# Transformer layer with causal rotary attention and shared plus routed experts

A Trainium2 kernel in raw Bass, and a series of changes to it. Each change is traced through the code, then its result is given.

`project` makes rotated queries and keys, split into three bf16 parts, and values; `attend` runs causal attention over units of one batch and four heads and writes the heads to DRAM. `feed` handles eight blocks of 512 tokens: the tensor engine runs one block's shared expert (`gate`, `up`, `turn_hidden`, `down`) interleaved with the next block's front part, which normalises, routes and places its tokens. `gpsimd` scatters each token's record into its expert's region of `scratch["rows"]` and its partial sum into `scratch["sums"]`, and fills the rows after each region's last token with `tail_row`. Then 39 slots of 128 rows are loaded, transposed through `front_ps`, run through the expert that owns the slot, added to their sums, normalised and scattered to `out`. The engines run their own queues, and counting semaphores order every buffer that passes between them.

## The inputs

The reference program's inputs, by name, type and shape:

~~~text
L0_attn_x: float32 [4, 1024, 256]
L0_attn_Wq: float32 [256, 256]
L0_attn_Wk: float32 [256, 256]
L0_attn_Wv: float32 [256, 256]
L0_attn_Wo: float32 [256, 256]
L0_ffn_ln_w: float32 [256]
L0_ffn_ln_b: float32 [256]
L0_ffn_router_w: float32 [256, 8]
L0_ffn_gate_w: float32 [8, 256, 512]
L0_ffn_up_w: float32 [8, 256, 512]
L0_ffn_down_w: float32 [8, 512, 256]
L0_ffn_sh_gate: float32 [256, 512]
L0_ffn_sh_up: float32 [256, 512]
L0_ffn_sh_down: float32 [512, 256]
~~~

## The kernel

This version passes the check below. Parts that the changes do not touch are left out, as marked.

~~~python
from contextlib import ExitStack
import itertools
import concourse.bass as bass
from concourse import mybir
import numpy as np
F32 = mybir.dt.float32
BF16 = mybir.dt.bfloat16
I32 = mybir.dt.int32
ALU = mybir.AluOpType
ACT = mybir.ActivationFunctionType
X = mybir.AxisListType.X
P = 128
BATCH, SEQ, D = 4, 1024, 256
HEADS = 16
DK = D // HEADS
TOKENS = BATCH * SEQ
DC = D // P
BLOCK = 512
BT = BLOCK // P
BLOCKS = TOKENS // BLOCK
TILES = TOKENS // P
SEQ_TILES = SEQ // P
GROUP = 4
GROUPS = HEADS // GROUP
UNITS = BATCH * GROUPS
GD = GROUP * DK
THETA = 10000.0
EPS = 1e-5
NEG = -3.0e38
PARTS = 3
K_PART = [0, 0, 1, 1, 0, 2]
Q_PART = [0, 1, 0, 1, 2, 0]
ROWS = DK * len(K_PART)
ROWS_MAX = ROWS + PARTS
EXPERTS = 8
INNER = 512
IC = INNER // P
REGION = TOKENS + P
SLOTS = TILES + EXPERTS - 1
RECORD = D + 16
def wait(eng, semaphore, value):
    if not isinstance(value, int) or value > 0:
        eng.wait_ge(semaphore, value)
def stand(eng, marker):
    eng.sem_inc(marker, 1)
class Bufs:
    def __init__(self, nc, ctx):
        self.nc, self.ctx = nc, ctx
    def sb(self, name, shape, dtype=F32):
        return self.ctx.enter_context(self.nc.sbuf_tensor(name, shape, dtype))
    def ps(self, name, shape, dtype=F32):
        return self.ctx.enter_context(self.nc.psum_tensor(name, shape, dtype))
    def sem(self, name):
        return self.ctx.enter_context(self.nc.semaphore(name))
def project(nc, io, keep, scratch):
    v_all = keep["v_all"]
    PAIRS = 2 * BLOCKS
    RING = 4
    with ExitStack() as ctx:
# ... lines 60 to 84 left out
        def _(sp):
            def load_x(i):
                sp.dma_start(x_t[:, i], x_cols[:, :, i * BLOCK:(i + 1) * BLOCK]).then_inc(x_loaded[i], 16)
            def store(k):
                i, which = k // 2, k % 2
                batch, odd = i // 2, i % 2
                sp.wait_ge(low_ready, k + 1)
                for g in range(GROUPS):
                    dst = scratch["qk"][which][batch * GROUPS + g].rearrange("n (e r) t -> n e r t", e=2)
                    sp.dma_start(dst[:, :, :, odd * BLOCK:(odd + 1) * BLOCK].rearrange("n e r t -> r n e t"),
                                 parts[g * 32:(g + 1) * 32, k % RING]).then_inc(stored[k % RING], 16)
            load_x(0)
            sp.dma_start(w_qk[:, 0], io["Wq"].rearrange("(c p) o -> p c o", p=P)).then_inc(wq_in, 16)
            sp.dma_start(tables[:, 0], io["tables"][:, 0]).then_inc(tables_in[0], 16)
            sp.dma_start(w_v[:], io["Wv"].rearrange("(c p) o -> p c o", p=P)).then_inc(wv_in, 16)
            sp.dma_start(w_qk[:, 1], io["Wk"].rearrange("(c p) o -> p c o", p=P)).then_inc(wk_in, 16)
            load_x(1)
            sp.dma_start(tables[:, 1], io["tables"][:, 1]).then_inc(tables_in[1], 16)
            sp.dma_start(keep["wo_t"][:], io["Wo"].rearrange("(c p) o -> p c o", p=P)).then_inc(wo_in, 16)
            for i in range(2, BLOCKS):
                load_x(i)
            for k in range(PAIRS):
                store(k)
            sp.wait_ge(wo_in, 16)
            for r in range(RING):
                sp.wait_ge(stored[r], 16 * GROUPS * PAIRS // RING)
        @block.tensor
        def _(pe):
            def pair(k):
                i, which = k // 2, k % 2
                wait(pe, qk_read, k - 1)
                for e in range(2):
                    for c in range(DC):
                        last = nc.tensor.matmul(qk_ps[:, k % 2, e], w_qk[:, which, c, e * P:(e + 1) * P],
                                                x_t[:, i, c], start=(c == 0), stop=(c == DC - 1))
                last.then_inc(qk_done, 1)
            def values(k):
                i, half = k // 2, k % 2
                wait(pe, v_kept, k - 1)
                for t in range(2):
                    for c in range(DC):
                        at = (2 * half + t) * P
                        last = nc.tensor.matmul(v_ps[:, k % 2, t], x_t[:, i, c, at:at + P], w_v[:, c],
                                                start=(c == 0), stop=(c == DC - 1))
                last.then_inc(v_done, 1)
            for i in range(BLOCKS):
                pe.wait_ge(x_loaded[i], 16)
                if i == 0:
                    pe.wait_ge(wq_in, 16)
                pair(2 * i)
                if i == 0:
                    pe.wait_ge(wv_in, 16)
                values(2 * i)
                if i == 0:
                    pe.wait_ge(wk_in, 16)
                pair(2 * i + 1)
                values(2 * i + 1)
        @block.scalar
        def _(act):
            def high(k):
                act.wait_ge(rot_ready, k + 1)
                wait(act, stored[k % RING], 16 * GROUPS * (k // RING))
                nc.scalar.copy(parts[:, k % RING, 0], rot[:, k % 2]).then_inc(high_ready, 1)
            def mid(k):
                act.wait_ge(rest_ready, k + 1)
                nc.scalar.copy(parts[:, k % RING, 1], rest[:, k % 2]).then_inc(mid_ready, 1)
            def keep_v(k):
                i, half = k // 2, k % 2
                batch, odd = i // 2, i % 2
                act.wait_ge(v_done, k + 1)
                dst = v_all[:, batch * GROUPS:(batch + 1) * GROUPS, odd * BT + 2 * half:odd * BT + 2 * half + 2]
                nc.scalar.copy(dst.rearrange("p g t e -> p t g e"),
                               v_ps[:, k % 2].rearrange("p t (g e) -> p t g e", g=GROUPS)).then_inc(v_kept, 1)
            for k in range(PAIRS):
                high(k)
                keep_v(k)
                mid(k)
# ... lines 162 to 195 left out
        def _(pool):
            nc.gpsimd.memset(keep["ident"][:], 0.0).then_inc(ident_half, 1)
            pool.wait_ge(ident_half, 1)
            nc.gpsimd.affine_select(out=keep["ident"][:], in_=keep["ident"][:], compare_op=ALU.not_equal, fill=1.0,
                                    base=0, pattern=[[-1, P]], channel_multiplier=1).then_inc(ident_made, 1)
            for k in range(PAIRS):
                pool.wait_ge(high_ready, k + 1)
                wait(pool, low_ready, k - 1)
                nc.gpsimd.tensor_tensor(rest[:, k % 2], rot[:, k % 2], parts[:, k % RING, 0],
                                        ALU.subtract).then_inc(rest_ready, 1)
# ... lines 206 to 217 left out
class Unit:
    RING = 3
    def __init__(self, i, slot, turn):
        self.i, self.slot, self.turn = i, slot, turn
# ... lines 222 to 236 left out
OWN_STEPS = 8
# ... lines 238 to 256 left out
def attend(nc, io, keep, scratch):
    ident, v_all = keep["ident"], keep["v_all"]
    RING = Unit.RING
    steps, pieces, places, EARLY = attend_plan()
    STEPS, PIECES = len(steps), len(pieces)
    DIAGONAL = [s for s, (c, mt, _) in enumerate(steps) if mt >= BT * c]
    STACK_DMAS = 2 * len(K_PART)
    PER_TURN = EXPERTS // ((UNITS - 4) // RING)
    with ExitStack() as ctx:
# ... lines 266 to 297 left out
        def _(sp):
            def load(u):
                if not u.exists():
                    return
                wait(sp, scores_done, 2 * STEPS * (u.i - 2))
                for stack, part, src in ((k_stack, K_PART, scratch["qk"][1]), (q_stack, Q_PART, scratch["qk"][0])):
                    for e, n in enumerate(part):
                        sp.dma_start(stack[e * DK:(e + 1) * DK, u.slot].rearrange("d h t -> d (h t)"),
                                     src[u.i, n].rearrange("(d h) t -> d (h t)", h=GROUP)).then_inc(loaded[u.slot], 16)
            def send_neg(u):
                if not u.exists():
                    return
                sp.wait_ge(neg_split, 4 * (u.i + 1))
                for n in range(PARTS):
                    dst = q_stack[ROWS + n:ROWS + n + 1, u.slot]
                    sp.dma_start(dst.rearrange("o h (t c) -> o (h t) c", c=P),
                                 neg_parts[:, n]).then_inc(neg_loaded, 16)
            def store_heads(u, c):
                if isinstance(u.i, int) and u.i < 0:
                    return
                sp.wait_ge(normed, 2 * u.i + c + 1)
                sp.dma_start(scratch["heads"][u.i, c],
                             heads_out[:, c].rearrange("p t h d -> p (t h d)")).then_inc(heads_stored[c], 16)
            def step(u):
                load(u.ahead(2))
                store_heads(u.ahead(-1), 1)
                store_heads(u, 0)
                send_neg(u.ahead(1))
            load(Unit.number(0))
            sp.wait_ge(loaded[0], 16 * STACK_DMAS)
            load(Unit.number(1))
            send_neg(Unit.number(0))
            each_unit(sp, step)
            store_heads(Unit.number(UNITS - 1), 1)
            for c in range(2):
                sp.wait_ge(heads_stored[c], 16 * UNITS)
# ... lines 334 to 402 left out
            def step(u):
                for s in range(STEPS):
                    behind = u if s else u.ahead(-1)
                    ahead = u.ahead(1) if s < OWN_STEPS else u.ahead(2)
                    if s == 2:
                        turn_out(u.ahead(-1), 1)
                    if s == 6:
                        turn_out(u, 0)
                    if s == 9:
                        turn_max(u.ahead(1))
                    score(u, s, 0)
                    find_max(ahead, places[3 * s])
                    score(u, s, 1)
                    find_max(ahead, places[3 * s + 1])
                    times_v(behind, (s - 1) % STEPS)
                    find_max(ahead, places[3 * s + 2])
# ... lines 419 to 428 left out
        def _(act):
# ... lines 430 to 436 left out
            def copy_out(u, c):
                if isinstance(u.i, int) and u.i < 0:
                    return
                act.wait_ge(pv_done, STEPS * u.i + (BT if c == 0 else STEPS))
                wait(act, out_turned, 2 * u.i + c - 1)
                nc.scalar.copy(out_t[:, c], out_ps[:]).then_inc(out_copied, 1)
            def negate(u):
                if not u.exists():
# ... lines 445 to 456 left out
            def step(u):
                for s in range(STEPS):
                    if s == 1:
                        copy_out(u.ahead(-1), 1)
                    if s == 5:
                        copy_out(u, 0)
                    if s == 8:
                        load_weights(u)
                    if s == 9:
                        negate(u.ahead(1))
                    exp(u, s)
# ... lines 468 to 471 left out
        def _(dve):
            def reduce(u, which):
                if not u.exists():
                    return
                for n in which:
# ... lines 477 to 480 left out
                    nc.vector.tensor_reduce(maxima[:, u.slot, chunk, h0:h0 + heads, t],
                                            max_ps[:, n % 2, :heads * keys].rearrange("p (h k) -> p h k", h=heads),
                                            X, ALU.max).then_inc(piece_reduced, 1)
            def combine(u):
                if not u.exists():
                    return
                dve.wait_ge(piece_reduced, PIECES * (u.i + 1))
                both = maxima[:, u.slot, :, :, BT:]
                nc.vector.tensor_tensor(both[:, 0], both[:, 0], both[:, 1], ALU.max).then_inc(combined, 1)
            def normalise(u, c):
                if isinstance(u.i, int) and u.i < 0:
# ... lines 492 to 501 left out
            def step(u):
                for s in range(STEPS):
                    if s == 3:
                        normalise(u.ahead(-1), 1)
                    if s == 7:
                        normalise(u, 0)
                    if s == OWN_STEPS:
                        combine(u.ahead(1))
                    for slot in range(3 * s, 3 * s + 3):
                        reduce(u.ahead(1) if s < OWN_STEPS else u.ahead(2), places[slot])
# ... lines 512 to 555 left out
            def step(u):
                for s in range(STEPS):
                    if s in DIAGONAL:
                        drop_later_keys(u, s)
                    if s == 8:
                        group_v(u.ahead(1))
                    if s == 9:
                        split_neg(u.ahead(1))
# ... lines 564 to 567 left out
def by_batch(eng, step):
    step(0)
    with eng.Fori(1, BATCH - 1) as batch:
        step(batch)
    step(BATCH - 1)
def feed(nc, io, keep, scratch, out):
    ident, wo_t, gate_w, up_w, down_w = keep["ident"], keep["wo_t"], keep["gate"], keep["up"], keep["down"]
    ROW_RING, SUM_RING, CONSTS = 3, 3, 14
    with ExitStack() as ctx:
# ... lines 577 to 634 left out
        rows = b.sb("rows_in", [P, ROW_RING, RECORD])
        sums = b.sb("sums_in", [P, SUM_RING, D])
        rows_t = b.sb("rows_t", [P, 2, D])
        target_i = b.sb("target_i", [P, 2], I32)
        final = b.sb("final", [P, 2, D])
        slot_stats = b.sb("slot_stats", [P, 6])
        slot_moments = b.sb("slot_moments", [P, 2, 2])
        slot_var = b.sb("slot_var", [P, 1])
        slot_rstd = b.sb("slot_rstd", [P, 2])
        front_ps = b.ps("front_ps", [P, DC, BLOCK])
        gate_ps = b.ps("gate_ps", [P, 2, INNER])
        up_ps = b.ps("up_ps", [P, 2, INNER])
        hidden_ps = b.ps("hidden_ps", [P, INNER])
        down_ps = b.ps("down_ps", [P, D])
        ffn_in, small_in = b.sem("ffn_in"), b.sem("small_in")
        res_in = [b.sem("res_in0"), b.sem("res_in1")]
        heads_in = [b.sem("heads_in0"), b.sem("heads_in1")]
        const_step, vec_const = b.sem("const_step"), b.sem("vec_const")
        heads_turned, heads_t_kept = b.sem("heads_turned"), b.sem("heads_t_kept")
        wo_done, x1_made, xf_made = b.sem("wo_done"), b.sem("x1_made"), b.sem("xf_made")
        xf_turned, xf_t_kept = b.sem("xf_turned"), b.sem("xf_t_kept")
        routed, chosen_made, ranked, placed = (
            b.sem("routed"), b.sem("chosen_made"), b.sem("ranked"), b.sem("placed"))
        moments_made, rstd_made = b.sem("moments_made"), b.sem("rstd_made")
        pool_step = b.sem("pool_step")
        top_made, tanh_made, score_made, row_made, token_made = (
            b.sem("top_made"), b.sem("tanh_made"), b.sem("score_made"), b.sem("row_made"), b.sem("token_made"))
        rows_scattered = [b.sem("rows_scattered0"), b.sem("rows_scattered1")]
        sums_scattered = [b.sem("sums_scattered0"), b.sem("sums_scattered1")]
        row_tails_set, sum_tails_set = b.sem("row_tails_set"), b.sem("sum_tails_set")
        table_step, tables_made, tail_made = b.sem("table_step"), b.sem("tables_made"), b.sem("tail_made")
        rows_in = [b.sem(f"rows_in{r}") for r in range(ROW_RING)]
        sums_in = [b.sem(f"sums_in{r}") for r in range(SUM_RING)]
        rows_turned, rows_t_kept = b.sem("rows_turned"), b.sem("rows_t_kept")
        targets_made, slot_stats_made, slot_moments_made = (
            b.sem("targets_made"), b.sem("slot_stats_made"), b.sem("slot_moments_made"))
        slot_var_made, slot_rstd_made, final_made = (
            b.sem("slot_var_made"), b.sem("slot_rstd_made"), b.sem("final_made"))
        out_stored = [b.sem("out_stored0"), b.sem("out_stored1")]
        front_step = b.sem("front_step")
        gate_done, up_done, silu_made, hidden_made = (
            b.sem("gate_done"), b.sem("up_done"), b.sem("silu_made"), b.sem("hidden_made"))
        hidden_turned, hidden_t_kept, down_done, added = (
            b.sem("hidden_turned"), b.sem("hidden_t_kept"), b.sem("down_done"), b.sem("added"))
        block = ctx.enter_context(nc.Block())
        x_blocks = io["x"].rearrange("(n t p) d -> n p t d", t=BT, p=P)
        dve_stood, pool_stood = b.sem("dve_stood"), b.sem("pool_stood")
        VEC_STEPS = 16
        @block.sync
        def _(sp):
            def load(i, batch, odd):
                wait(sp, xf_made, i - 1)
                wait(sp, heads_turned, i - 1)
                sp.dma_start(res[:, odd], x_blocks[i]).then_inc(res_in[odd], 16)
                for g in range(GROUPS):
                    sp.dma_start(heads[:, odd, :, g], scratch["heads"][batch * GROUPS + g, odd].rearrange(
                        "p (t e) -> p t e", t=BT)).then_inc(heads_in[odd], 16)
            load(0, 0, 0)
            sp.dma_start(sh_gate[:], io["sh_gate"].rearrange("(c p) n -> p c n", p=P)).then_inc(ffn_in, 16)
            sp.dma_start(sh_up[:], io["sh_up"].rearrange("(c p) n -> p c n", p=P)).then_inc(ffn_in, 16)
            sp.dma_start(sh_down[:], io["sh_down"].rearrange("(c p) n -> p c n", p=P)).then_inc(ffn_in, 16)
            for e in range(EXPERTS):
                sp.dma_start(keep["down"][:, e], io["down_w"][e].rearrange("(c p) n -> p c n", p=P)).then_inc(
                    keep["down_in"], 16)
            def step(batch):
                load(2 * batch + 1, batch, 1)
                if not (isinstance(batch, int) and batch == BATCH - 1):
                    load(2 * batch + 2, batch + 1, 0)
            by_batch(sp, step)
            def load_rows(j):
                if j >= SLOTS:
                    return
                if j >= ROW_RING:
                    sp.wait_ge(rows_turned, j - ROW_RING + 1)
                    sp.wait_ge(targets_made, j - ROW_RING + 1)
                start = sp.value_load(source_i[0:1, j:j + 1], min_val=0, max_val=EXPERTS * REGION - P)
                sp.dma_start(rows[:, j % ROW_RING], scratch["rows"][bass.ds(start, P)]).then_inc(
                    rows_in[j % ROW_RING], 16)
            def load_sums(j):
                if j >= SLOTS:
                    return
                if j >= SUM_RING:
                    sp.wait_ge(added, TILES + j - SUM_RING + 1)
                start = sp.value_load(source_i[0:1, j:j + 1], min_val=0, max_val=EXPERTS * REGION - P)
                sp.dma_start(sums[:, j % SUM_RING], scratch["sums"][bass.ds(start, P)]).then_inc(
                    sums_in[j % SUM_RING], 16)
            sp.wait_ge(tables_made, 1)
            sp.wait_ge(row_tails_set, 16 * EXPERTS)
            for odd in range(2):
                sp.wait_ge(rows_scattered[odd], 16 * BT * BATCH)
            for j in range(ROW_RING):
                load_rows(j)
            sp.wait_ge(sum_tails_set, 16 * EXPERTS)
            for odd in range(2):
                sp.wait_ge(sums_scattered[odd], 16 * BT * BATCH)
            for j in range(2):
                load_sums(j)
            for j in range(SLOTS):
                load_rows(j + ROW_RING)
                load_sums(j + 2)
        @block.tensor
        def _(pe):
            def turn_heads(i, batch, odd):
                pe.wait_ge(heads_in[odd], 16 * GROUPS * (batch + 1))
                wait(pe, placed, i)
                for c in range(DC):
                    for t in range(BT):
                        last = nc.tensor.transpose(
                            front_ps[:, c, t * P:(t + 1) * P],
                            heads[:, odd, t, 2 * c:2 * c + 2].rearrange("p g e -> p (g e)"), ident[:])
                last.then_inc(heads_turned, 1)
            def times_wo(i, batch, odd):
                pe.wait_ge(heads_t_kept, i + 1)
                for t in range(BT):
                    for c in range(DC):
                        last = nc.tensor.matmul(front_ps[:, t // 2, t % 2 * D:(t % 2 + 1) * D],
                                                heads_t[:, c, t * P:(t + 1) * P], wo_t[:, c],
                                                start=(c == 0), stop=(c == DC - 1))
                last.then_inc(wo_done, 1)
            def turn_xf(i, batch, odd):
                pe.wait_ge(xf_made, i + 1)
                for c in range(DC):
                    for t in range(BT):
                        last = nc.tensor.transpose(front_ps[:, c, t * P:(t + 1) * P],
                                                   xf[:, t, c * P:(c + 1) * P], ident[:])
                last.then_inc(xf_turned, 1)
# ... lines 761 to 776 left out
            def gate(i, t, odd):
                pe.wait_ge(xf_t_kept, i + 1)
                wait(pe, silu_made, BT * i + t - 1)
                for c in range(DC):
                    last = nc.tensor.matmul(gate_ps[:, t % 2], xf_t[:, odd, c, t * P:(t + 1) * P], sh_gate[:, c],
                                            start=(c == 0), stop=(c == DC - 1))
                last.then_inc(gate_done, 1)
            def up(i, t, odd):
                wait(pe, hidden_made, BT * i + t - 1)
                for c in range(DC):
                    last = nc.tensor.matmul(up_ps[:, t % 2], xf_t[:, odd, c, t * P:(t + 1) * P], sh_up[:, c],
                                            start=(c == 0), stop=(c == DC - 1))
                last.then_inc(up_done, 1)
            def turn_hidden(i, t):
                pe.wait_ge(hidden_made, BT * i + t + 1)
                wait(pe, hidden_t_kept, BT * i + t)
                for c in range(IC):
                    last = nc.tensor.transpose(hidden_ps[:, c * P:(c + 1) * P],
                                               hidden[:, t % 2, c * P:(c + 1) * P], ident[:])
                last.then_inc(hidden_turned, 1)
            def down(i, t):
                pe.wait_ge(hidden_t_kept, BT * i + t + 1)
                wait(pe, added, BT * i + t)
                for c in range(IC):
                    last = nc.tensor.matmul(down_ps[:], hidden_t[:, t % 2, c * P:(c + 1) * P], sh_down[:, c],
                                            start=(c == 0), stop=(c == IC - 1))
                last.then_inc(down_done, 1)
            def front_alone(n, batch, odd):
                for part in (turn_heads, times_wo, turn_xf, route, count_ranks):
                    part(n, batch, odd)
            def turn_rows(j):
                if j >= SLOTS:
                    return
                pe.wait_ge(rows_in[j % ROW_RING], 16 * (j // ROW_RING + 1))
                if j < 2:
                    pe.wait_ge(placed, BLOCKS)
                else:
                    pe.wait_ge(rows_t_kept, j - 1)
                for c in range(DC):
                    last = nc.tensor.transpose(front_ps[:, j % 2, c * P:(c + 1) * P],
                                               rows[:, j % ROW_RING, c * P:(c + 1) * P], ident[:])
                last.then_inc(rows_turned, 1)
            def expert_gate(j):
                if j >= SLOTS:
                    return
                e = pe.value_load(owner_i[0:1, j:j + 1], min_val=0, max_val=EXPERTS - 1)
                pe.wait_ge(rows_t_kept, j + 1)
                pe.wait_ge(silu_made, TILES + j - 1)
                for c in range(DC):
                    last = nc.tensor.matmul(gate_ps[:, j % 2], rows_t[:, j % 2, c * P:(c + 1) * P], gate_w[:, e, c],
                                            start=(c == 0), stop=(c == DC - 1))
                last.then_inc(gate_done, 1)
            def expert_up(j):
                if j >= SLOTS:
                    return
                e = pe.value_load(owner_i[0:1, j:j + 1], min_val=0, max_val=EXPERTS - 1)
                pe.wait_ge(hidden_made, TILES + j - 1)
                for c in range(DC):
                    last = nc.tensor.matmul(up_ps[:, j % 2], rows_t[:, j % 2, c * P:(c + 1) * P], up_w[:, e, c],
                                            start=(c == 0), stop=(c == DC - 1))
                last.then_inc(up_done, 1)
            def expert_down(j):
                e = pe.value_load(owner_i[0:1, j:j + 1], min_val=0, max_val=EXPERTS - 1)
                pe.wait_ge(hidden_t_kept, TILES + j + 1)
                pe.wait_ge(added, TILES + j)
                for c in range(IC):
                    last = nc.tensor.matmul(down_ps[:], hidden_t[:, j % 2, c * P:(c + 1) * P], down_w[:, e, c],
                                            start=(c == 0), stop=(c == IC - 1))
                last.then_inc(down_done, 1)
            def block_step(i, odd, nxt):
                def front(part):
                    if nxt is not None:
                        part(i + 1, nxt, 1 - odd)
                gate(i, 0, odd)
                up(i, 0, odd)
                front(turn_heads)
                gate(i, 1, odd)
                turn_hidden(i, 0)
                up(i, 1, odd)
                front(times_wo)
                down(i, 0)
                gate(i, 2, odd)
                turn_hidden(i, 1)
                up(i, 2, odd)
                down(i, 1)
                gate(i, 3, odd)
                turn_hidden(i, 2)
                up(i, 3, odd)
                if nxt is None:
                    pe.wait_ge(tables_made, 1)
                    pe.wait_ge(keep["weights_in"], 16 * 2 * EXPERTS)
                    pe.wait_ge(keep["down_in"], 16 * EXPERTS)
                    turn_rows(0)
                    turn_rows(1)
                front(turn_xf)
                down(i, 2)
                if nxt is None:
                    expert_gate(0)
                turn_hidden(i, 3)
                if nxt is None:
                    expert_up(0)
                front(route)
                down(i, 3)
                front(count_ranks)
            def step(batch):
                block_step(2 * batch, 0, batch)
                last = isinstance(batch, int) and batch == BATCH - 1
                block_step(2 * batch + 1, 1, None if last else batch + 1)
            pe.wait_ge(const_step, CONSTS)
            pe.wait_ge(small_in, 16 * 3)
# ... lines 887 to 889 left out
            for j in range(SLOTS):
                expert_gate(j + 1)
                turn_hidden(BLOCKS, j)
                expert_up(j + 1)
                turn_rows(j + 2)
                expert_down(j)
        @block.scalar
        def _(act):
# ... lines 898 to 900 left out
            def keep_heads(i, batch, odd):
                act.wait_ge(heads_turned, i + 1)
                wait(act, wo_done, i)
                nc.scalar.copy(heads_t[:], front_ps[:]).then_inc(heads_t_kept, 1)
            def keep_xf(i, batch, odd):
                act.wait_ge(xf_turned, i + 1)
                wait(act, up_done, BT * (i - 1))
                nc.scalar.copy(xf_t[:, odd], front_ps[:]).then_inc(xf_t_kept, 1)
            def scale_rows(i, batch, odd):
                act.wait_ge(top_made, i + 1)
# ... lines 911 to 918 left out
                wait(act, hidden_made, BT * i + t - 1)
                nc.scalar.activation(silu[:, t % 2], gate_ps[:, t % 2], ACT.Silu).then_inc(silu_made, 1)
            def keep_hidden(i, t):
                act.wait_ge(hidden_turned, BT * i + t + 1)
                wait(act, down_done, BT * i + t - 1)
                nc.scalar.copy(hidden_t[:, t % 2], hidden_ps[:]).then_inc(hidden_t_kept, 1)
            def keep_rows(j):
                if j >= SLOTS:
                    return
                act.wait_ge(rows_turned, j + 1)
                if j >= 2:
                    act.wait_ge(up_done, TILES + j - 1)
                nc.scalar.copy(rows_t[:, j % 2], front_ps[:, j % 2, :D]).then_inc(rows_t_kept, 1)
            def block_step(i, odd, nxt):
                def front(part):
                    if nxt is not None:
                        part(i + 1, nxt, 1 - odd)
                make_silu(i, 0)
                front(keep_heads)
                make_silu(i, 1)
                keep_hidden(i, 0)
                make_silu(i, 2)
                keep_hidden(i, 1)
                make_silu(i, 3)
                keep_hidden(i, 2)
                if nxt is None:
                    keep_rows(0)
                    keep_rows(1)
                    make_silu(BLOCKS, 0)
                front(keep_xf)
                keep_hidden(i, 3)
                front(scale_rows)
            def step(batch):
                block_step(2 * batch, 0, batch)
                last = isinstance(batch, int) and batch == BATCH - 1
                block_step(2 * batch + 1, 1, None if last else batch + 1)
            keep_heads(0, 0, 0)
            keep_xf(0, 0, 0)
            scale_rows(0, 0, 0)
            by_batch(act, step)
            for j in range(SLOTS):
                if j + 1 < SLOTS:
                    make_silu(BLOCKS, j + 1)
                keep_hidden(BLOCKS, j)
                keep_rows(j + 2)
        @block.vector
        def _(dve):
# ... lines 966 to 987 left out
            def norm_first(i, batch, odd):
                dve.wait_ge(rstd_made, 2 * i + 1)
                wait(dve, added, BT * (i - 1))
                for t in range(BT):
                    last = nc.vector.tensor_scalar(x1[:, odd, t], res[:, odd, t], moments[:, t, 0:1],
# ... lines 993 to 1006 left out
            def choose(i, batch, odd):
# ... lines 1008 to 1010 left out
                wide = [P, BT, EXPERTS]
                nc.vector.tensor_reduce(top[:], logits, X, ALU.max).then_inc(top_made, 1)
                dve.wait_ge(top_made, i + 1)
                link(i, nc.vector.tensor_tensor(is_top[:], logits, top[:].unsqueeze(2).to_broadcast(wide), ALU.is_ge))
# ... lines 1015 to 1051 left out
            def add_shared(i, t, odd, batch):
# ... lines 1053 to 1055 left out
                nc.vector.scalar_tensor_tensor(total[:, odd, t], x1[:, odd, t], 2.0, down_ps[:],
                                               ALU.mult, ALU.add).then_inc(added, 1)
            count = [0]
            def chain(instruction):
                count[0] += 1
                instruction.then_inc(table_step, 1)
                dve.wait_ge(table_step, count[0])
            def make_tables():
                chain(nc.vector.tensor_copy(tail[:], lane_i[:]))
                chain(nc.vector.tensor_tensor(tail[:], tail[:], counts[:], ALU.add))
                nc.vector.tensor_copy(tail_i[:], tail[:]).then_inc(tail_made, 1)
                chain(nc.vector.tensor_scalar(tiles[:], counts[:], float(P - 1), None, ALU.add))
                chain(nc.vector.tensor_copy(ceil_i[:], tiles[:]))
# ... lines 1069 to 1086 left out
                chain(nc.vector.scalar_tensor_tensor(base[:], owner[:], float(REGION), base[:], ALU.mult, ALU.add))
                nc.vector.tensor_copy(source_i[:], base[:]).then_inc(tables_made, 1)
            def block_step(i, odd, batch, nxt):
                def front(part):
                    if nxt is not None:
                        part(i + 1, nxt, 1 - odd)
                times_up(i, 0)
                times_up(i, 1)
                front(add_heads)
                add_shared(i, 0, odd, batch)
                front(norm_first)
                times_up(i, 2)
                add_shared(i, 1, odd, batch)
                front(norm_second)
                times_up(i, 3)
                add_shared(i, 2, odd, batch)
                if nxt is None:
                    times_up(BLOCKS, 0)
                front(choose)
                add_shared(i, 3, odd, batch)
                front(find_place)
            def step(batch):
                last = isinstance(batch, int) and batch == BATCH - 1
                block_step(2 * batch, 0, batch, batch)
                if last:
                    make_tables()
                block_step(2 * batch + 1, 1, batch, None if last else batch + 1)
            def add_sum(j):
                dve.wait_ge(down_done, TILES + j + 1)
                dve.wait_ge(sums_in[j % SUM_RING], 16 * (j // SUM_RING + 1))
                if j >= 2:
                    dve.wait_ge(out_stored[j % 2], 16 * (j // 2))
                nc.vector.tensor_tensor(final[:, j % 2], down_ps[:], sums[:, j % SUM_RING],
                                        ALU.add).then_inc(added, 1)
                nc.vector.tensor_copy(target_i[:, j % 2:j % 2 + 1],
                                      rows[:, j % ROW_RING, D:D + 1]).then_inc(targets_made, 1)
                dve.wait_ge(added, TILES + j + 1)
                if j >= 1:
                    dve.wait_ge(slot_moments_made, j)
                nc.vector.bn_stats(slot_stats[:], final[:, j % 2]).then_inc(slot_stats_made, 1)
                dve.wait_ge(slot_stats_made, j + 1)
                stand(dve, dve_stood)
                nc.vector.bn_aggr(slot_moments[:, j % 2], slot_stats[:]).then_inc(slot_moments_made, 1)
            def normalise(j):
                dve.wait_ge(slot_rstd_made, j + 1)
                dve.wait_ge(slot_moments_made, j + 1)
                nc.vector.tensor_scalar(final[:, j % 2], final[:, j % 2], slot_moments[:, j % 2, 0:1],
                                        slot_rstd[:, j % 2:j % 2 + 1], ALU.subtract, ALU.mult).then_inc(final_made, 1)
            nc.vector.memset(counts[:], 0.0).then_inc(vec_const, 1)
# ... lines 1136 to 1139 left out
            for odd in range(2):
                nc.vector.tensor_scalar(token[:, odd], token_i[:], float(odd * BLOCK), None,
                                        ALU.add).then_inc(vec_const, 1)
            dve.wait_ge(vec_const, 4)
# ... lines 1144 to 1146 left out
            for j in range(SLOTS):
                if j + 1 < SLOTS:
                    times_up(BLOCKS, j + 1)
                if j >= 1:
                    normalise(j - 1)
# ... lines 1152 to 1154 left out
        def _(pool):
# ... lines 1156 to 1164 left out
            nc.gpsimd.memset(ones_e[:], 1.0).then_inc(const_step, 1)
            nc.gpsimd.memset(tail_row[:], 0.0).then_inc(const_step, 1)
            nc.gpsimd.memset(row[:], 0.0).then_inc(const_step, 1)
            pool.wait_ge(const_step, 11)
            nc.gpsimd.tensor_copy(tail_row[:, D:D + 1], tail_token_i[:]).then_inc(const_step, 1)
            nc.gpsimd.tensor_copy(number[:], number_i[:]).then_inc(const_step, 1)
            nc.gpsimd.affine_select(out=before[:], in_=before[:], compare_op=ALU.is_gt, fill=0.0, base=0,
                                    pattern=[[1, P]], channel_multiplier=-1).then_inc(const_step, 1)
            pool.wait_ge(const_step, CONSTS)
            def make_rstd(i, which):
                k = 2 * i + which
                pool.wait_ge(moments_made, k + 1)
                stand(pool, pool_stood)
                nc.gpsimd.tensor_scalar(var_eps[:], moments[:, :, 1], EPS, None, ALU.add).then_inc(pool_step, 1)
                pool.wait_ge(pool_step, k + 1)
                nc.gpsimd.tensor_tensor(rstd[:], var_eps[:], minus_half[:], ALU.pow).then_inc(rstd_made, 1)
            def scatter_rows(i, odd):
                pool.wait_ge(placed, i + 1)
                pool.wait_ge(row_made, i + 1)
                pool.wait_ge(token_made, i + 1)
                stand(pool, pool_stood)
                for t in range(BT):
                    nc.gpsimd.indirect_dma_start(
                        scratch["rows"], bass.IndirectOffsetOnAxis(place_i[:, odd, t:t + 1], 0),
                        row[:, odd, t], None).then_inc(rows_scattered[odd], 16)
            def scatter_sums(i, odd):
                pool.wait_ge(added, BT * (i + 1))
                stand(pool, pool_stood)
                for t in range(BT):
                    nc.gpsimd.indirect_dma_start(
                        scratch["sums"], bass.IndirectOffsetOnAxis(place_i[:, odd, t:t + 1], 0),
                        total[:, odd, t], None).then_inc(sums_scattered[odd], 16)
            def set_tails():
                pool.wait_ge(tail_made, 1)
                for e in range(EXPERTS):
                    nc.gpsimd.indirect_dma_start(scratch["rows"], bass.IndirectOffsetOnAxis(tail_i[:, e:e + 1], 0),
                                                 tail_row[:], None).then_inc(row_tails_set, 16)
                for e in range(EXPERTS):
                    nc.gpsimd.indirect_dma_start(scratch["sums"], bass.IndirectOffsetOnAxis(tail_i[:, e:e + 1], 0),
                                                 tail_row[:, :D], None).then_inc(sum_tails_set, 16)
            def front(i, odd):
                make_rstd(i, 0)
                make_rstd(i, 1)
                scatter_rows(i, odd)
            def step(batch):
                front(2 * batch + 1, 1)
                scatter_sums(2 * batch, 0)
                if not (isinstance(batch, int) and batch == BATCH - 1):
                    front(2 * batch + 2, 0)
                else:
                    set_tails()
                scatter_sums(2 * batch + 1, 1)
            def make_slot_rstd(j):
                pool.wait_ge(slot_moments_made, j + 1)
                nc.gpsimd.tensor_scalar(slot_var[:], slot_moments[:, j % 2, 1:2], EPS, None,
                                        ALU.add).then_inc(slot_var_made, 1)
                if j >= 2:
                    pool.wait_ge(final_made, j - 1)
                pool.wait_ge(slot_var_made, j + 1)
                nc.gpsimd.tensor_tensor(slot_rstd[:, j % 2:j % 2 + 1], slot_var[:], minus_half[:, 0:1],
                                        ALU.pow).then_inc(slot_rstd_made, 1)
            def scatter_out(j):
                pool.wait_ge(final_made, j + 1)
                pool.wait_ge(targets_made, j + 1)
                if j >= 1:
                    pool.wait_ge(out_stored[(j - 1) % 2], 16 * ((j - 1) // 2 + 1))
                nc.gpsimd.indirect_dma_start(
                    out, bass.IndirectOffsetOnAxis(target_i[:, j % 2:j % 2 + 1], 0),
                    final[:, j % 2], None).then_inc(out_stored[j % 2], 16)
            front(0, 0)
            by_batch(pool, step)
            for j in range(SLOTS):
                if j >= 1:
                    scatter_out(j - 1)
                make_slot_rstd(j)
            scatter_out(SLOTS - 1)
            pool.wait_ge(out_stored[0], 16 * ((SLOTS + 1) // 2))
            pool.wait_ge(out_stored[1], 16 * (SLOTS // 2))
def layer(nc, io, out):
    scratch = {
        "qk": [nc.dram_tensor(f"{n}_parts", [UNITS, PARTS, GD, SEQ], BF16).ap() for n in "qk"],
        "heads": nc.dram_tensor("heads_rows", [UNITS, 2, P, BT * GD], F32).ap(),
        "rows": nc.dram_tensor("expert_rows", [EXPERTS * REGION, RECORD], F32).ap(),
        "sums": nc.dram_tensor("expert_sums", [EXPERTS * REGION, D], F32).ap(),
# ... lines 1249 to 1265 left out
_INPUTS = {
# ... lines 1267 to 1271 left out
def kernel(**inputs):
# ... lines 1273 to 1285 left out
    io = {name: nc.dram_tensor(f"in_{name}", a.shape, mybir.dt.from_np(a.dtype), kind="ExternalInput").ap()
          for name, a in arrays.items()}
    out = nc.dram_tensor("out", [TOKENS + P, D], F32, kind="ExternalOutput").ap()
# ... lines 1289 to 1292 left out
~~~

## The check

Each version is built for the chip and then run in the instruction-level simulator with its race detector on. The run must end, and the outputs must be finite and agree with the reference within bounds. A version can fail by a data race (a PSUM bank conflict among them), a semaphore race, a deadlock, NaN or inf, wrong values, a read of memory that it has not written, or a refusal by the build. The simulator fills memory that was never written with NaN and refuses most reads of bytes that still belong to an earlier tile.

## Change 1, to the kernel above

~~~diff
--- before.py
+++ after.py
@@ -661,8 +661,8 @@
             b.sem("top_made"), b.sem("tanh_made"), b.sem("score_made"), b.sem("row_made"), b.sem("token_made"))
         rows_scattered = [b.sem("rows_scattered0"), b.sem("rows_scattered1")]
         sums_scattered = [b.sem("sums_scattered0"), b.sem("sums_scattered1")]
-        row_tails_set, sum_tails_set = b.sem("row_tails_set"), b.sem("sum_tails_set")
-        table_step, tables_made, tail_made = b.sem("table_step"), b.sem("tables_made"), b.sem("tail_made")
+        tails_set, table_step, tables_made, tail_made = (
+            b.sem("tails_set"), b.sem("table_step"), b.sem("tables_made"), b.sem("tail_made"))
         rows_in = [b.sem(f"rows_in{r}") for r in range(ROW_RING)]
         sums_in = [b.sem(f"sums_in{r}") for r in range(SUM_RING)]
         rows_turned, rows_t_kept = b.sem("rows_turned"), b.sem("rows_t_kept")
@@ -719,12 +719,11 @@
                 sp.dma_start(sums[:, j % SUM_RING], scratch["sums"][bass.ds(start, P)]).then_inc(
                     sums_in[j % SUM_RING], 16)
             sp.wait_ge(tables_made, 1)
-            sp.wait_ge(row_tails_set, 16 * EXPERTS)
+            sp.wait_ge(tails_set, 16 * 2 * EXPERTS)
             for odd in range(2):
                 sp.wait_ge(rows_scattered[odd], 16 * BT * BATCH)
             for j in range(ROW_RING):
                 load_rows(j)
-            sp.wait_ge(sum_tails_set, 16 * EXPERTS)
             for odd in range(2):
                 sp.wait_ge(sums_scattered[odd], 16 * BT * BATCH)
             for j in range(2):
@@ -1198,10 +1197,9 @@
                 pool.wait_ge(tail_made, 1)
                 for e in range(EXPERTS):
                     nc.gpsimd.indirect_dma_start(scratch["rows"], bass.IndirectOffsetOnAxis(tail_i[:, e:e + 1], 0),
-                                                 tail_row[:], None).then_inc(row_tails_set, 16)
-                for e in range(EXPERTS):
+                                                 tail_row[:], None).then_inc(tails_set, 16)
                     nc.gpsimd.indirect_dma_start(scratch["sums"], bass.IndirectOffsetOnAxis(tail_i[:, e:e + 1], 0),
-                                                 tail_row[:, :D], None).then_inc(sum_tails_set, 16)
+                                                 tail_row[:, :D], None).then_inc(tails_set, 16)
             def front(i, odd):
                 make_rstd(i, 0)
                 make_rstd(i, 1)
~~~

The change replaces `row_tails_set` and `sum_tails_set` with one semaphore, `tails_set`, interleaves the two kinds of tail scatter, and waits once before the row loads. Two things are to be checked: whether `16 * 2 * EXPERTS` is reached only when all tail scatters to `scratch["rows"]` and `scratch["sums"]` have landed, and whether no tail scatter depends on work that follows the sync engine's earlier wait.

`set_tails` issues two scatters for each of 8 experts, one to `scratch["rows"]` and one to `scratch["sums"]`, each with `.then_inc(tails_set, 16)`. That is 16 scatters and 256 increments, and `16 * 2 * EXPERTS` is 256. A partial total would not tell which scatters had landed, but the whole total needs the full 16 of every one. The sync engine passes this wait before `load_rows(0)`, and so before `load_sums(0)` further down the same queue.

On `gpsimd` the last step runs `front(7, 1)`, `scatter_sums(6, 0)`, `set_tails()`, `scatter_sums(7, 1)`. The second waits for `added` at 28, which `add_shared(6, 3)` supplies; `set_tails` waits for `tail_made`, and the vector engine calls `make_tables()` between the steps of blocks 6 and 7. The loaded rows are first used by `turn_rows(0)` in PE's step of block 7, so no tail scatter needs a row load. The sum scatters of block 7 do need PE to pass `turn_rows(0)`, and the waits on `sums_scattered` still stand after the row loads. The wait closes no circle.

Verdict: it passes the check.

Result: the version passed the check.

## Change 2, to the kernel above

~~~diff
--- before.py
+++ after.py
@@ -724,7 +724,6 @@
                 sp.wait_ge(rows_scattered[odd], 16 * BT * BATCH)
             for j in range(ROW_RING):
                 load_rows(j)
-            sp.wait_ge(sum_tails_set, 16 * EXPERTS)
             for odd in range(2):
                 sp.wait_ge(sums_scattered[odd], 16 * BT * BATCH)
             for j in range(2):
~~~

The change removes the sync engine's wait on `sum_tails_set` before the loads from `scratch["sums"]`, leaving the waits on `sums_scattered`. Two things are to be checked: whether every tail row of `scratch["sums"]` that `load_sums` reads is known to have landed before the read, and whether the remaining waits on `sums_scattered` cover every placed row that `load_sums` reads.

On `gpsimd` the last step runs `set_tails()` and then `scatter_sums(2 * batch + 1, 1)`, which is `scatter_sums(7, 1)`. All eight sum tail scatters are thus issued before the four scatters of block 7, all through the `gpsimd` DMA queue. The DMA page of the Trainium skill says that a DMA generated on this path has its +1 posted by all 16 engines whatever its shape, and that this increment is strongly ordered: it lands only after every earlier write of that engine. The sync engine still waits for `sums_scattered[1]` at 256, which needs the full 16 of each scatter of block 7. Each of the 16 engines has then posted an increment behind its share of the tail writes, so every tail row has landed before `load_sums(0)`.

Each placed row is written by one of the scatters in `scatter_sums`: 4 tiles in each of 4 blocks for either value of `odd`, 16 increments each. `16 * BT * BATCH` is 256, the whole total on each semaphore. Both waits stand before the first `load_sums`, so the placed rows are covered.

Verdict: it passes the check.

Result: the version passed the check.

## Change 3, on top of change 1

~~~diff
--- before.py
+++ after.py
@@ -1224,8 +1224,6 @@
             def scatter_out(j):
                 pool.wait_ge(final_made, j + 1)
                 pool.wait_ge(targets_made, j + 1)
-                if j >= 1:
-                    pool.wait_ge(out_stored[(j - 1) % 2], 16 * ((j - 1) // 2 + 1))
                 nc.gpsimd.indirect_dma_start(
                     out, bass.IndirectOffsetOnAxis(target_i[:, j % 2:j % 2 + 1], 0),
                     final[:, j % 2], None).then_inc(out_stored[j % 2], 16)
~~~

The change removes from `scatter_out` the wait for the preceding slot's scatter, so that scatters of neighbouring slots may be in flight together. Two things are to be checked: whether scatters to `out` that may overlap never write the same row, padding rows at and above `TOKENS` included, and whether `final[:, j % 2]` and `target_i` are rewritten only after the scatter that reads them has finished.

`tail_row` is a single tile: its column `D` takes `tail_token_i`, and `set_tails` scatters this same tile behind the rows of each of the 8 experts. Padding in any expert's last slot therefore carries targets from the same `P`, which `add_sum` copies into `target_i` and `scatter_out` writes to. `counts` is data; an expert with 1 to 127 rows fills one slot, and the slot before it may be another expert's partly filled last one. Both then write some of the same padding rows of `out`.

`scatter_out(j)` now waits for `final_made` and `targets_made` at `j + 1`. The chain behind these runs through `add_sum(j)`, whose wait on `out_stored[j % 2]` covers slot `j - 2`; for the other semaphore `add_sum(j - 1)` saw only `16 * ((j - 1) // 2)`, 16 short of slot `j - 1`. The DMA page of the Trainium skill says nothing orders DMAs across the 16 engines, so the two writes race.

`final[:, j % 2]` and `target_i` remain guarded by that wait in `add_sum`.

Verdict: it fails with a data race.

Result: the version failed with a data race.

~~~text
RaceCondition: Single-core race (core 0)
WRITE(out) without proper synchronization with prior op WRITE(out) that updates out_stored0 to 112, but this WRITE only waited on out_stored0 >= 96. Both are SDMA packets (numbered per (queue, engine) ring, over the whole run, in the order their producers registered them): prior is packet #92 on SWDGE queue 0 (qPoolDynamic) engine 5; current is packet #93 on SWDGE queue 0 (qPoolDynamic) engine 8: different SDMA engines of one queue, and nothing but a waited semaphore orders packets across engines. Remedy: wait the earlier DMA's semaphore before issuing the later one, or keep every packet of on [cut]
[cut]
~~~

## Change 4, to the kernel above

~~~diff
--- before.py
+++ after.py
@@ -1188,9 +1188,9 @@
                         scratch["rows"], bass.IndirectOffsetOnAxis(place_i[:, odd, t:t + 1], 0),
                         row[:, odd, t], None).then_inc(rows_scattered[odd], 16)
             def scatter_sums(i, odd):
-                pool.wait_ge(added, BT * (i + 1))
-                stand(pool, pool_stood)
                 for t in range(BT):
+                    pool.wait_ge(added, BT * i + t + 1)
+                    stand(pool, pool_stood)
                     nc.gpsimd.indirect_dma_start(
                         scratch["sums"], bass.IndirectOffsetOnAxis(place_i[:, odd, t:t + 1], 0),
                         total[:, odd, t], None).then_inc(sums_scattered[odd], 16)
~~~

The change makes `scatter_sums` wait on `added` and call `stand` before each tile's scatter, in place of once per block. Two things are to be checked: whether `added` at `BT * i + t + 1` implies that `total[:, odd, t]` of block `i` has been written, and whether each value of `sums_scattered` that is waited on is reached only when all scatters it stands for have landed.

`add_shared` writes `total[:, odd, t]` and adds 1 to `added` when the write completes. `block_step` calls it with `t` from 0 to 3, block after block, on the vector engine's in-order queue, and `add_sum` adds to the same count only after these 32. The value `BT * i + t + 1` therefore stands for `add_shared(i, t)`. While that tile's scatter is in flight, `add_shared(i, t + 1)` writes the next slice of 256 columns, not the one being read. The places are ready too: `front(i, odd)` ran earlier on `gpsimd`, and its `scatter_rows` waited for `placed` at `i + 1`.

Each scatter adds 16 to `sums_scattered[odd]`, and 4 tiles in 4 blocks make 256 for each `odd`. The sync engine waits for `16 * BT * BATCH`, which is 256, so it needs the full 16 of all sixteen scatters. Earlier issue alters only intermediate counts. The scatters keep their order; the wait at `t` = 3 is `BT * (i + 1)`, the value formerly required before the first tile, and the other three are lower, so nothing new can block.

Verdict: it passes the check.

Result: the version passed the check.
